# A change to a kernel

A Trainium2 kernel in raw Bass. Each change is traced through the code before it is run; then its result is given, and at the end why.

## The inputs

From the reference program:

~~~python
kernel_name = 'mk_decoder_preln_d2_seqx_r8_8fcdd1'
~~~

The reference program's inputs, by name, type and shape:

~~~text
x: float32 [2, 256, 512]
ctx_4096: float32 [2, 512, 512]
L0_xattn_x1_scale: float32 [1]
L0_xattn_x1_zp: float32 [1]
L0_xattn_x2_scale: float32 [1]
L0_xattn_x2_zp: float32 [1]
L0_ffn_w_gate: float32 [1376, 512]
L0_ffn_w_up: float32 [1376, 512]
L0_ffn_w_down: float32 [512, 1376]
L1_attn_freqs_cos: float32 [1, 64]
L1_attn_freqs_sin: float32 [1, 64]
L1_attn_wq: float32 [4096, 512]
L1_attn_wk: float32 [1024, 512]
L1_attn_wv: float32 [1024, 512]
L1_attn_wo: float32 [512, 4096]
L1_attn_k_cache: float32 [128, 32, 8, 128]
L1_attn_v_cache: float32 [128, 32, 8, 128]
L1_attn_block_idx: int32 [16]
L1_xattn_Wq: float32 [1536, 512]
L1_xattn_Wk: float32 [384, 512]
L1_xattn_Wv: float32 [384, 512]
L1_xattn_Wo: float32 [512, 1536]
L1_ffn_gate_w: float32 [512, 8]
L1_ffn_expert_w: float32 [8, 512, 512]
~~~

## The kernel

This version passes the check below. Parts that the changes do not touch are left out, as marked.

~~~python
from contextlib import ExitStack
import numpy as np
import concourse.bass as bass
from concourse import mybir
F32, BF16, U32, I32 = mybir.dt.float32, mybir.dt.bfloat16, mybir.dt.uint32, mybir.dt.int32
U16 = mybir.dt.uint16
F8, FR = mybir.dt.float8e4, mybir.dt.float32r
ALU, ACT, AX = mybir.AluOpType, mybir.ActivationFunctionType, mybir.AxisListType
P = 128
B, S, D = 2, 256, 512
TOK = B * S
RT = TOK // P
KT = D // P
CTX = 512
TOPK = int(np.log(D))
LAGS = TOPK - 1
HALF = D // 2 + 1
MX = 32
INTER = 1376
IT = -(-INTER // P)
IP = IT * P
ROUND = 1.5 * 2.0 ** 23
EXPONENT = 0x7F800000
EXPONENT16 = 0x7F80
TINY = 2.0 ** -100
# ... lines 26 to 30 left out
KK = KEYS // P
# ... lines 32 to 49 left out
FIRST_TILES = (("k", 0), ("q", 0), ("q", 1), ("k", 1), ("q", 2), ("q", 3), ("k", 2), ("k", 3))
# ... lines 51 to 53 left out
def decoder_kernel(nc, x, ctx, ctx_t, qscale, wgu, wd, dft, idft, nyq, freqs, wq1, wk1, wv1, wo1,
                   kcache, vcache, block_idx, wq2, wk2, wv2, wo2, gate_w, expert_w, out):
    es = ExitStack()
    with es:
# ... lines 58 to 61 left out
        X = sb("X", [P, RT, D])
        h_base = nc.sbuf_base
        H = sb("H", [P, RT, D])
# ... lines 65 to 68 left out
        identf = sb("identf", [P, P])
# ... lines 70 to 73 left out
        stats = sb("stats", [P, RT, 6])
        mean_var = sb("mean_var", [P, RT, 2])
        neg_mean = sb("neg_mean", [P, RT])
        parts2 = sb("parts2", [P, RT, D // 64])
        var_eps = sb("var_eps", [P, RT])
        rstd = sb("rstd", [P, RT])
# ... lines 80 to 83 left out
        dzs = sb("dzs", [P, 2])
        dconst = sb("dconst", [P, 1])
        rowsum = sb("rowsum", [P, RT])
# ... lines 87 to 97 left out
        blkinv = sb("blkinv", [P, IP // MX])
        blkscale = sb("blkscale", [P, IP // MX])
# ... lines 100 to 129 left out
        KNH = parts_at("KNH", base2 + 16384, 2048).rearrange("p (g t) -> p g t", g=KV1)
# ... lines 131 to 138 left out
        G = [at(offset, LAGS * D).rearrange("p (i f) -> p i f", i=LAGS) for offset in (23808, 38144, 0, 11520)]
        DG = [at(34048, 1024), at(21760, 512)]
        KC = at(0, 4096).rearrange("p (b g t) -> p b g t", b=NSEL, g=KV1)
        KN = at(16384, 2048).rearrange("p (g t) -> p g t", g=KV1)
# ... lines 143 to 157 left out
        idle = EV0[:, 0, CTX // P:KK, :].rearrange("p k c -> p (k c)")
# ... lines 159 to 179 left out
        HQ = at(65536, 2048, BF16).rearrange("p (r f) -> p r f", r=RT)
        IQT = at(69632, IP, BF16).rearrange("p (k t) -> p k t", k=IT)
        H8 = at(72448, D, F8)
        HQ_COPY = at(42240, 2048, BF16).rearrange("p (r f) -> p r f", r=RT)
        WGU = at(106688, KT * 2 * IP, BF16).rearrange("p (k c) -> p k c", k=KT)
        WD = at(106688 + KT * 2 * IP * 2, IT * D, BF16).rearrange("p (k o) -> p k o", k=IT)
        WQ = at(86016, 2048).rearrange("p (j k c) -> p j k c", j=GH, k=KT)
        WO = at(94208, 2048).rearrange("p (j o) -> p j o", j=GH)
        QTH = parts_at("QTH", base + 102400, 2048).rearrange("p (j t) -> p j t", j=GH)
# ... lines 189 to 207 left out
        QT = at(133120, 2048).rearrange("p (j t) -> p j t", j=GH)
        KCL = parts_at("KCL", base, 4096).rearrange("p (b g t) -> p b g t", b=NSEL, g=KV1)
        KNL = parts_at("KNL", base + 16384, 2048).rearrange("p (g t) -> p g t", g=KV1)
# ... lines 211 to 213 left out
        QTL = parts_at("QTL", base + 133120, 2048).rearrange("p (j t) -> p j t", j=GH)
        HTL = parts_at("HTL", h_base, 2048).rearrange("p (k t) -> p k t", k=KT)
        OTL = parts_at("OTL", ht_base, 2048).rearrange("p (j t) -> p j t", j=GH)
        PS = es.enter_context(nc.psum_tensor("PS", [P, 8, 512], F32))
        def bank(n):
            return PS[:, n, :]
# ... lines 220 to 228 left out
        names = """x_in qs_in dft_in freqs_in gw_in bidx_in ctxn_in ctxt_in ew_in wx_in0 wx_in1 wx_in2 wx_in3 kc_in vc_in
            wq_rounded cn_scaled cn_clipped
            vn_out0 vn_out1 vr_in v_hi v_ready pt_hi w2_in w2_hi w2_ready
            ek_in spilled kch_ready kcl_ready w_hi w_ready ht_hi ht_lo q_raw q_hi ot_hi exw_hi exw_ready
            wkv_in wk_in wo_in exw_in0 exw_in1 h2_out out_done
# ... lines 234 to 240 stand in the diff
            ot_half ot_half_hi ot_half_ev q_moved ot_moved q_psum q_cos q_ready vn_psum vn_ev
            sc_ready nmax_ready exp_done rsum_ready pn_ready pt_psum pt_out1 pt_out0 ot_psum ot_ev
            y_psum y_added
            lg_psum lg_diff lg_exp me_psum me_added""".split()
        s = {n: sem(n) for n in names}
# ... lines 246 to 252 left out
        NCH = IT
        CHUNKS = [2 * D] * NCH + [IP] * (D // P)
        CONTEXT_AT = {0: (0,), 2: (1, 2), 3: (3,), 4: (4,), 5: (5,), 6: (6,), 7: (7,), 13: (8, 9)}
        CONTEXT_LATE = ((10, 11, 12), (13, 14, 15))
# ... lines 257 to 260 left out
        def chunk_blocks(c):
            return (2, D // MX) if c < NCH else (1, IP // MX)
        def interleaved(ap, c):
            t, _ = chunk_blocks(c)
            return ap.rearrange("p (t e b) -> p t e b", t=t, e=MX)
        def tops(c):
            n, (t, _) = CHUNKS[c], chunk_blocks(c)
            half, quarter = (top_scratch[int(c >= NCH)][:, a:b] for a, b in ((0, n // 2), (n // 2, 3 * n // 4)))
            return [ap.rearrange("p (t e b) -> p t e b", t=t, e=MX >> i + 1) for i, ap in enumerate((half, quarter))]
# ... lines 270 to 272 left out
        def repeated(ap, c):
            t, b = chunk_blocks(c)
            return of_blocks(ap, c).unsqueeze(2).broadcast_to([P, t, MX, b])
# ... lines 276 to 295 left out
        def blocks(ap, n):
            return ap.rearrange("p (b e) -> p b e", e=MX)
        def spread(ap, nb):
            return ap[:, 0:nb].unsqueeze(2).broadcast_to([P, nb, MX])
        block = es.enter_context(nc.Block())
        @block.sync
        def _(sp):
            def load_chunk(c):
                if c >= 4:
                    sp.wait_ge(s["wq_rounded"], c - 3)
                dst = weight_chunk(c)
                if c < NCH:
                    src = wgu[c * 2 * P:(c + 1) * 2 * P, :].rearrange("(t p) f -> p t f", p=P)
                    dst = dst.rearrange("p (t f) -> p t f", t=2)
                else:
                    src = wd[(c - NCH) * P:(c - NCH + 1) * P, :]
                sp.dma_start(dst, src).then_inc(s[f"wx_in{c % 4}"], 16)
            load_chunk(0)
            sp.dma_start(X[:], x.rearrange("(r p) f -> p r f", p=P)).then_inc(s["x_in"], 16)
# ... lines 315 to 326 left out
            sp.wait_ge(s["h_ready"], RT)
# ... lines 328 to 330 left out
            for n in range(1, 4):
                load_chunk(n + 1)
                sp.wait_ge(s["cn_used"], n)
# ... lines 334 to 428 left out
            sp.wait_ge(s["b_psum"], RT)
# ... lines 430 to 444 left out
            sp.wait_ge(s["down_used"], RT)
# ... lines 446 to 465 left out
            for r in range(RT):
                sp.wait_ge(s["me_added"], RT * (NEXP - 1) + r + 1)
                sp.dma_start(out[r * P:(r + 1) * P, :], X[:, r, :]).then_inc(s["out_done"], 16)
            sp.wait_ge(s["out_done"], 16 * RT)
        @block.gpsimd
        def _(pool):
            pool.memset(identf[:], 0.0).then_inc(s["pool_chain"], 1)
# ... lines 473 to 485 left out
            def layer_norm(stage, halves=range(2)):
                if stage < 3:
                    pool.wait_ge(s["ln_var"], stage + 1)
                    pool.tensor_tensor(rstd[:], var_eps[:], minus_half[:], ALU.pow).then_inc(s["ln_rstd"], 1)
                    return
                for half in halves:
                    rows = slice(2 * half, 2 * half + 2)
                    pool.wait_ge(s["ln_var"], norm_steps(stage) + half + 1)
                    pool.tensor_tensor(rstd[:, rows], var_eps[:, rows], minus_half[:, rows], ALU.pow)\
                        .then_inc(s["ln_rstd"], 1)
            layer_norm(0)
            def context_quantised(n):
# ... lines 498 to 501 left out
                pool.tensor_scalar(CQ[:, n // 2, (n % 2) * 2:(n % 2) * 2 + 2, :], CN, qconst[:, 0:1], qconst[:, 1:2],
                                   ALU.mult, ALU.add).then_inc(s["cn_used"], 1)
# ... lines 504 to 508 left out
            pool.wait_ge(s["qs_ready"], 1)
# ... lines 510 to 527 left out
            def attention(first, groups, hd):
                def group(g, gg, first_group=False, last=False):
                    for u in range(UNITS):
                        pool.wait_ge(s["rsum_ready"], UNITS * gg + u + 1)
                        pool.tensor_tensor(PR[:, u % 4, :], PR[:, u % 4, :],
                                           rsum[:, u % 4:u % 4 + 1].broadcast_to([P, KEYS]),
                                           ALU.mult).then_inc(s["pn_ready"], 1)
# ... lines 535 to 567 left out
        def _(act):
            def transposed(i):
                c0 = S if i == 1 else 0
                for k in (0, 2):
                    act.wait_ge(s["ht_psum"], KT * i + k + 1)
                    act.activation(HT[:, k, c0:TOK], bank(k)[:, c0:TOK], ACT.Copy).then_inc(s["ht_act"], 1)
                if i:
                    for k in range(KT):
# ... lines 576 to 578 left out
                        act.activation(fr(HTH[:, k, :]), HT[:, k, :], ACT.Copy).then_inc(s["ht_hi"], 1)
            def squared(stage):
                act.wait_ge(s["ln_mean"], stage + 1)
# ... lines 582 to 584 left out
            def weight_hi(raw, hi, heads=1):
                act.activation(fr(hi), raw, ACT.Copy).then_inc(s["w_hi"], heads)
            def context_step(n):
                act.wait_ge(s["ectx_psum"], n + 1)
                b, m = divmod(n, 8)
                if m < 4:
                    o, i = EK0[:, m, b, 0:CTX], bank(6 + n % 2)[0:HD2, :]
                else:
                    o, i = EV0[:, b, m - 4, :], bank(6 + n % 2)[:, 0:KV2 * HD2]
                act.activation(o, i, ACT.Copy).then_inc(s["ectx_ev"], 1)
            def weight_step(w):
# ... lines 596 to 600 left out
                else:
                    d, part = divmod(w - NCH, 2)
                    k0, k1 = (0, 8) if part == 0 else (8, IT)
                    act.activation(WD[:, k0:k1, d * P:(d + 1) * P],
                                   bankb(4 + w % 2)[:, 0:(k1 - k0) * P].rearrange("p (k c) -> p k c", c=P),
                                   ACT.Copy).then_inc(s["wt_ev"], 1)
            def tap_diagonals(r):
                if r == 0:
                    act.wait_ge(s["tapw_ready"], 1)
                    act.wait_ge(s["ident"], 1)
                    act.wait_ge(s["cn_used"], 4)
# ... lines 612 to 616 left out
            def caps(c):
# ... lines 618 to 620 left out
                for cap, sign in zip(block_caps[c % 2], (1.0, -1.0)):
                    act.activation(of_blocks(cap, c), of_blocks(block_top[c % 2], c), ACT.Copy, scale=1.5 * sign)\
# ... lines 623 to 625 left out
            def context_clipped(n):
                act.wait_ge(s["cn_scaled"], n + 1)
                act.activation(CN, CN, ACT.Identity, bias=qconst[:, 2:3]).then_inc(s["act_chain"], 1)
                act.wait_ge(s["act_chain"], 2 * n + 1)
                act.activation(CN, CN, ACT.Relu, bias=qconst[:, 3:4], scale=-1.0).then_inc(s["act_chain"], 1)
                act.wait_ge(s["act_chain"], 2 * n + 2)
                act.activation(CN, CN, ACT.Relu, bias=qconst[:, 4:5], scale=-1.0).then_inc(s["cn_clipped"], 1)
# ... lines 633 to 641 left out
            for c in range(len(CHUNKS)):
# ... lines 643 to 646 left out
                for n in CONTEXT_AT.get(c, ()):
                    context_step(n)
# ... lines 649 to 657 left out
            act.wait_ge(s["dzs_ready"], 1)
            for b in range(B):
                act.wait_ge(s["csum_psum"], b + 1)
                act.activation(CSD[:, b, :], bank(4 + b), ACT.Copy, scale=dzs[:, 0:1]).then_inc(s["csum_used"], 1)
            for n in CONTEXT_LATE[0]:
                context_step(n)
            def quantised_out(r, bk, psum, ready):
                act.wait_ge(s[psum], r + 1)
# ... lines 666 to 677 stand in the diff
                if r >= 2:
                    act.wait_ge(s["sg_free"], r - 1)
                act.activation(SG[r % 2], PS[:, 0:3, :].rearrange("p a n -> p (a n)")[:, 0:IP], ACT.Silu)\
                   .then_inc(s["tanh_ready"], 1)
            def inner_transposed(r, part):
                k0, k1 = ((0, 8), (8, IT))[part]
                act.wait_ge(s["iqt_psum"], 2 * r + part + 1)
                act.activation(IQT[:, k0:k1, :],
                               bankb(6)[:, 0:(k1 - k0) * P].rearrange("p (k c) -> p k c", c=P),
                               ACT.Copy).then_inc(s["iqt_ready"], 1)
# ... lines 688 to 690 left out
            for r in range(1, RT):
                if r == RT - 1:
                    gate_tanh(1)
                quantised_out(r, 6 + r % 2, "hqt_psum", "hqt_ready")
            def new_values_out1(n):
                act.wait_ge(s["vn_psum"], n + 1)
                if n >= 2:
# ... lines 698 to 708 stand in the diff
                if r + 2 < RT:
                    gate_tanh(r + 2)
                elif r == RT - 1:
                    new_values_out1(2)
                inner_transposed(r, 1)
                if r == 0:
                    act.wait_ge(s["spilled"], 32)
                    act.wait_ge(s["kc_in"], 16 * NSEL)
                for b in ((0,), (4,), (8, 12), ())[r]:
# ... lines 718 to 723 stand in the diff
            def rope_cos(n, table):
                act.wait_ge(s["q_psum"], n + 1)
                act.wait_ge(s["q_raw"], n)
                act.activation(QTMP, bank(B_MISC), ACT.Copy, scale=table[:, 0:1]).then_inc(s["q_cos"], 1)
            def first_cos(p):
# ... lines 729 to 731 left out
                act.activation(QTMP, bank(FIRST_BANKS[p]), ACT.Copy,
                               scale=(rope_k if FIRST_TILES[p][0] == "k" else rope_q)[:, 0:1]).then_inc(s["q_cos"], 1)
            def attention(first, groups, rotated, hd, new_values_out, prepare):
                tiles = PK if first else GH
                q_out, q_hi, v_out = (Q_OUT2, Q_HI2, V_OUT2) if first else (Q_OUT, Q_HI, V_OUT)
                def queries_out(G, j):
# ... lines 738 to 740 left out
                    else:
# ... lines 742 to 744 left out
                        act.activation(QT[:, j, :], bank(B_MISC), ACT.Copy,
                                       scale=float(hd) ** -0.5).then_inc(s["q_raw"], heads_done(first, j))
                def queries_hi(G, j):
                    act.wait_ge(s["q_raw"], KPAIRS + GH * G + j + 1)
                    act.activation(fr(QTH[:, j, :]), QT[:, j, :], ACT.Copy).then_inc(s["q_hi"], heads_done(first, j))
                def head_out(G, j):
                    act.wait_ge(s["ot_psum"], GH * G + j + 1)
                    act.activation(fr(OTH[0:hd, j, :]), bank(B_OT)[0:hd, :], ACT.Copy).then_inc(s["ot_hi"], 1)
                def exps(U, slot, pair):
                    act.wait_ge(s["nmax_ready"], U + 1)
                    act.activation(PR[:, slot, :], SC[pair][:, 0:KEYS], ACT.Exp, bias=nmax[:, slot:slot + 1],
                                   accum_out=psum_exp[:, slot:slot + 1]).then_inc(s["exp_done"], 1)
                def group(g, tail, last):
                    for u in range(UNITS):
# ... lines 759 to 766 left out
                        for half in range(2):
                            act.wait_ge(s["pt_psum"], 2 * U + half + 1)
                            act.activation(fr(PTH[:, (u // 4) % 2, 3 * half:3 * half + 3, u % 4 * P:(u % 4 + 1) * P]),
                                           bank(B_PT[half])[:, 0:3 * P].rearrange("p (k c) -> p k c", k=3),
                                           ACT.Copy).then_inc(s["pt_hi"], 1)
# ... lines 772 to 785 left out
                        if not first and u == (2 if tail else 4):
                            act.wait_ge(s["vr_in"], 16 * (g + 1))
                            act.activation(fr(VSH), VS1, ACT.Copy).then_inc(s["v_hi"], 1)
                        if first and u == (3 if tail else 4):
                            for i, (a, b) in enumerate(V2_PIECES):
                                act.wait_ge(s["vr_in"], 16 * KV1 + 48 * (g - KV1) + 16 * 3)
                                act.activation(fr(VH2[:, a:b, :]), VR2[i], ACT.Copy).then_inc(s["v_hi"], 1)
# ... lines 793 to 821 left out
            def second_weights_hi():
# ... lines 823 to 826 left out
                act.activation(fr(WK2H), WK2, ACT.Copy).then_inc(s["w2_hi"], 1)
# ... lines 828 to 830 left out
            for h in range(KV2):
                act.activation(fr(EKH[:, h, :, 0:CTX]), EK[:, h, :, 0:CTX], ACT.Copy).then_inc(s["kch_ready"], 1)
            act.activation(fr(WV2H), WV2, ACT.Copy).then_inc(s["w2_hi"], 1)
            transposed(2)
            for n in range(KV2):
                act.wait_ge(s["vn_psum"], 4 + n + 1)
                act.activation(EK[:, n, :, CTX:KEYS], bank(n)[0:HD2, :].rearrange("p (b t) -> p b t", b=B),
                               ACT.Copy).then_inc(s["vn_ev"], 1)
# ... lines 839 to 846 left out
            def first_experts_hi():
                for e in range(2):
                    act.wait_ge(s[f"exw_in{e}"], 16)
                    act.activation(fr(EXWH[:, e]), EXW[:, e], ACT.Copy).then_inc(s["exw_hi"], 1)
# ... lines 851 to 854 left out
            def expert_hi(i, e):
                act.wait_ge(s[f"exw_in{e}"], 16 * (i + 1))
                act.activation(fr(EXWH[:, e]), EXW[:, e], ACT.Copy).then_inc(s["exw_hi"], 1)
# ... lines 858 to 861 left out
        def _(dve):
            chain = [0]
            def step(ins):
                chain[0] += 1
                ins.then_inc(s["dve_chain"], 1)
                dve.wait_ge(s["dve_chain"], chain[0])
            def layer_norm(stage, first=None, second=None):
                if stage < 3:
                    def summed(out):
                        step(dve.tensor_reduce(parts2[:], parts.rearrange("p r (b e) -> p r b e", e=8),
                                               AX.X, ALU.add))
                        step(dve.tensor_reduce(out, parts2[:], AX.X, ALU.add))
                    for r in range(RT):
                        ins = dve.tensor_reduce(parts[:, r, :], X[:, r, :].rearrange("p (b e) -> p b e", e=8),
                                                AX.X, ALU.add)
                    step(ins)
                    summed(mean_var[:, :, 0])
                    dve.tensor_scalar(neg_mean[:], mean_var[:, :, 0], -1.0 / D, None, ALU.mult)\
                       .then_inc(s["ln_mean"], 1)
                    step(dve.tensor_scalar(mean_var[:, :, 0], mean_var[:, :, 0], 1.0 / D, None, ALU.mult))
                    if first:
                        first()
                    for r in range(RT):
                        dve.wait_ge(s["ln_squared"], RT * stage + r + 1)
                        ins = dve.tensor_reduce(parts[:, r, :], H[:, r, :].rearrange("p (b e) -> p b e", e=8),
                                                AX.X, ALU.add)
                    step(ins)
                    summed(var_eps[:])
                    dve.tensor_scalar(var_eps[:], var_eps[:], 1.0 / D, 1e-5, ALU.mult, ALU.add)\
                       .then_inc(s["ln_var"], 1)
# ... lines 892 to 906 stand in the diff
                        ins = dve.bn_aggr(mean_var[:, i, :], stats[:, i, :])
                    step(ins)
                    dve.tensor_scalar(var_eps[:, r - 1:r + 1], mean_var[:, r - 1:r + 1, 1], 1e-5, None, ALU.add)\
                       .then_inc(s["ln_var"], 1)
            def transposed(i):
                c0 = S if i == 1 else 0
# ... lines 913 to 920 left out
            def block_scale(src, nb, down):
                step(dve.tensor_reduce(blkamax[:, 0:nb], src, AX.X, ALU.max, apply_absolute_value=True))
                a = blkamax[:, 0:nb].bitcast(U32)
                step(dve.tensor_scalar(a, a, EXPONENT, None, ALU.bitwise_and))
                step(dve.tensor_scalar(blkscale[:, 0:nb], blkamax[:, 0:nb], TINY, down, ALU.max, ALU.mult))
                step(dve.reciprocal(blkinv[:, 0:nb], blkscale[:, 0:nb]))
            def weight_exponents(c):
                dve.wait_ge(s[f"wx_in{c % 4}"], 16 * (c // 4 + 1))
                halves = weight_chunk(c).bitcast(U16).rearrange("p (n h) -> p n h", h=2)
                dve.tensor_scalar(weight_magic(c).bitcast(U16), halves[:, :, 1], EXPONENT16, None, ALU.bitwise_and)\
                   .then_inc(s["wexp_ready"], 1)
            def weight_shifted(c):
                w = weight_chunk(c)
                dve.wait_ge(s["magic_ready"], c + 1)
                dve.scalar_tensor_tensor(w, weight_magic(c), ROUND / 2, w, ALU.mult, ALU.subtract)\
                   .then_inc(s["wx_shifted"], 1)
            def weight_top(c):
# ... lines 938 to 940 left out
                dve.tensor_reduce(of_blocks(block_top[c % 2], c), tops(c)[1].rearrange("p t e b -> p t b e"),
                                  AX.X, ALU.max).then_inc(s["amax_ready"], 1)
            def weight_halves(c, i):
                src = tops(c)[0] if i else interleaved(weight_magic(c), c)
                n = MX >> i + 1
# ... lines 946 to 949 left out
                dve.tensor_tensor(tops(c)[i], src[:, :, 0:n, :], src[:, :, n:2 * n, :], ALU.max)\
                   .then_inc(s["tops_ready"], 1)
            def weight_rounded(c):
# ... lines 953 to 955 left out
                dve.scalar_tensor_tensor(WQ8[:, c % 2, 0:CHUNKS[c]], weight_magic(c), ROUND / 2, weight_chunk(c),
                                         ALU.mult, ALU.subtract).then_inc(s["wq_rounded"], 1)
            def weight_least(c):
                dve.wait_ge(s["amax_ready"], c + 1)
                dve.tensor_scalar(of_blocks(block_step[c % 2], c), of_blocks(block_top[c % 2], c), 0.25, None, ALU.mult)\
# ... lines 961 to 974 left out
            def weight_step(c, begun=False):
# ... lines 976 to 987 left out
                if ahead:
                    weight_top(c + 1)
                weight_capped(c, 1)
                if ahead:
                    weight_least(c + 1)
# ... lines 993 to 1006 stand in the diff
                else:
                    q8 = q8.rearrange("p (e b) -> p e b", e=MX)
# ... lines 1009 to 1015 stand in the diff
            weight_top(0)
            weight_least(0)
            weight_grid(0)
            dve.wait_ge(s["x_in"], 16)
            layer_norm(0, lambda: weight_shifted(0), lambda: weight_rounded(0))
            dve.wait_ge(s["qs_in"], 16)
            dve.reciprocal(inv_s[:], qs[:].rearrange("p (i c) -> p c i", c=2)[:, 0, :]).then_inc(s["qs_ready"], 1)
            transposed(0)
            def quantised_constants():
                step(dve.tensor_tensor(s12[:], qs[:, 0:1], qs[:, 2:3], ALU.mult))
                step(dve.tensor_scalar(dz[:], qs[:].rearrange("p (i c) -> p c i", c=2)[:, 1, :], -1.0, 128.0,
                                       ALU.mult, ALU.add))
                step(dve.tensor_scalar(dzs[:], dz[:], s12[:, 0:1], None, ALU.mult))
                dve.tensor_scalar(dconst[:], dzs[:, 0:1], dz[:, 1:2], float(D), ALU.mult, ALU.mult)\
                   .then_inc(s["dzs_ready"], 1)
                dve.wait_ge(s["dzs_ready"], 1)
            def rope_constants():
# ... lines 1033 to 1035 left out
                step(dve.tensor_scalar(rope_k[64:128, 1:2], cs[64:128, 1:2], -1.0, None, ALU.mult))
                step(dve.tensor_scalar(rope_q[:], rope_k[:], float(HD1) ** -0.5, None, ALU.mult))
# ... lines 1038 to 1043 left out
            for i in range(2):
                dve.tensor_tensor(SQ[:, i, :], SQ[:, i, :], SQ[:, i + 2, :], ALU.add).then_inc(s["power_ready"], 1)
# ... lines 1046 to 1057 left out
            step(dve.tensor_scalar(rowbase[:], rowbase[:], 2.0 * D, None, ALU.mult))
            dve.tensor_tensor(tapoff[:], top_at[:, :, 0:LAGS],
                              rowbase[:].unsqueeze(2).broadcast_to([P, RT, LAGS]), ALU.add)\
               .then_inc(s["off_ready"], 1)
            step(dve.tensor_reduce(tapm[:], tapv[:], AX.X, ALU.max))
            dve.tensor_tensor(tapv[:], tapv[:], tapm[:].unsqueeze(2).broadcast_to([P, RT, TOPK]), ALU.subtract)\
# ... lines 1064 to 1066 left out
            step(dve.tensor_reduce(tapm[:], tapw[:], AX.X, ALU.add))
            step(dve.reciprocal(tapm[:], tapm[:]))
            dve.tensor_tensor(tapw[:], tapw[:], tapm[:].unsqueeze(2).broadcast_to([P, RT, TOPK]), ALU.mult)\
# ... lines 1070 to 1072 left out
            for r in range(RT):
                dve.wait_ge(s["tap_psum"], r + 1)
                dve.tensor_tensor(X[:, r, :], X[:, r, :], bank(r), ALU.add).then_inc(s["tap_added"], 1)
            dve.wait_ge(s["tap_added"], RT)
            layer_norm(1, quantised_constants, rope_constants)
            dve.wait_ge(s["h_ready"], 2 * RT)
            for r in range(RT):
                h = H[:, r, :]
                step(dve.tensor_scalar(h, h, inv_s[:, 0:1], qs[:, 1:2], ALU.mult, ALU.add))
# ... lines 1082 to 1091 stand in the diff
                dve.scalar_tensor_tensor(X[:, r, :], H[:, r, :], rowsum[:, r:r + 1], X[:, r, :],
# ... lines 1093 to 1107 stand in the diff
                sg = SG[r % 2]
                dve.tensor_tensor(sg, sg, PS[:, 3:6, :].rearrange("p a n -> p (a n)")[:, 0:IP], ALU.mult)\
# ... lines 1110 to 1125 stand in the diff
                dve.scalar_tensor_tensor(dst[0:64, :], bank(bk)[64:128, :], table[64:128, 1:2], QTMP[0:64, :],
                                         ALU.mult, ALU.add)
                dve.scalar_tensor_tensor(dst[64:128, :], bank(bk)[0:64, :], table[0:64, 1:2], QTMP[64:128, :],
                                         ALU.mult, ALU.add).then_inc(s["q_raw"], 1)
            def split_rows(n, lo, raw, hi, heads=1):
                dve.wait_ge(s["q_raw"], n + 1)
# ... lines 1132 to 1134 left out
            def attention(first, groups, rotated, hd, first_rows, last_queries, prepare):
                tiles = PK if first else GH
                q_out, q_split, v_out = (Q_OUT2, Q_SPLIT2, V_OUT2) if first else (Q_OUT, Q_SPLIT, V_OUT)
                def row_max(U, slot, pair):
                    dve.wait_ge(s["sc_ready"], U + 1)
                    dve.tensor_reduce(nmax[:, slot:slot + 1], SC[pair][:, 0:KEYS], AX.X, ALU.max, negate=True)\
                       .then_inc(s["nmax_ready"], 1)
                def row_sum(U, slot):
                    dve.wait_ge(s["exp_done"], U + 1)
                    dve.reciprocal(rsum[:, slot:slot + 1], psum_exp[:, slot:slot + 1]).then_inc(s["rsum_ready"], 1)
# ... lines 1145 to 1156 left out
                def output_added(G, r, bk):
                    dve.wait_ge(s["y_psum"], RT * G + r + 1)
                    dve.tensor_tensor(X[:, r, :], X[:, r, :], bank(bk), ALU.add).then_inc(s["y_added"], 1)
# ... lines 1160 to 1220 left out
            def first_rows(p):
                kind, n = FIRST_TILES[p]
                if kind == "k":
                    dst, hi, lo = (k[:, 2 * n:2 * n + 2, :].rearrange("p g t -> p (g t)") for k in (KN, KNH, KNL))
                else:
                    dst, hi, lo = (q[:, n, :] for q in (QT, QTH, QTL))
# ... lines 1227 to 1261 left out
            for r in range(RT):
                ins = dve.max(top8[:, r, :], logit[:, r, :])
            step(ins)
            for r in range(RT):
                ins = dve.max_index(top_at[:, r, :], top8[:, r, :], logit[:, r, :])
# ... lines 1267 to 1273 left out
            for r in range(RT):
                dve.tensor_scalar(wexp[:, r, :], iota8[:], gate_at[:, r, 0:1], gate_p[:, 0, r:r + 1],
                                  ALU.is_equal, ALU.mult)
                ins = dve.tensor_scalar(wexp2[:, r, :], iota8[:], gate_at[:, r, 1:2], gate_p[:, 1, r:r + 1],
# ... lines 1278 to 1280 left out
            def two_experts(i, last):
                for e in range(2):
                    for r in range(RT):
                        dve.wait_ge(s["me_psum"], RT * (2 * i + e) + r + 1)
                        dve.scalar_tensor_tensor(X[:, r, :], bank(4 * e + r), wexp[:, r, bass.ds(2 * i + e, 1)],
                                                 X[:, r, :], ALU.mult, ALU.add).then_inc(s["me_added"], 1)
# ... lines 1287 to 1294 left out
        def _(pe):
            def transposed(i, rows=range(RT)):
                for r in rows:
                    pe.wait_ge(s["h_ready"], RT * (i and i + 2) + r + 1)
# ... lines 1299 to 1307 left out
            def context_step(n):
                b, m = divmod(n, 8)
                pe.wait_ge(s["ctxt_in"], 16 * (b + 1))
                if n >= 2:
                    pe.wait_ge(s["ectx_ev"], n - 1)
                for k in range(KT):
                    if m < 4:
                        mm = pe.matmul(bank(6 + n % 2)[0:HD2, :], EWK[:, k, m * HD2:(m + 1) * HD2], CTXT[:, k, :],
                                       start=k == 0, stop=k == KT - 1)
                    else:
                        mm = pe.matmul(bank(6 + n % 2)[:, 0:KV2 * HD2], CTXT[:, k, (m - 4) * P:(m - 3) * P],
                                       EWV[:, k, :], start=k == 0, stop=k == KT - 1)
                mm.then_inc(s["ectx_psum"], 1)
# ... lines 1321 to 1344 left out
            for n in CONTEXT_AT[0]:
                context_step(n)
            weight_step(1)
            pe.wait_ge(s["power_ready"], 2)
            for r in range(RT):
                o, rows = bank(r)[:, 0:HALF], slice(r * P, (r + 1) * P)
# ... lines 1351 to 1353 left out
            def taps(r):
                pe.wait_ge(s["dg_ready"], TOPK * (r + 1))
                pe.wait_ge(tap_in[r], 16 * LAGS)
                for k in range(TOPK):
                    src = H[:, r, :] if k == LAGS else G[r][:, k, :]
                    mm = pe.matmul(bank(r), tap_diagonal(r, k), src, start=k == 0, stop=k == LAGS)
                mm.then_inc(s["tap_psum"], 1)
            for c in range(2, len(CHUNKS)):
# ... lines 1362 to 1364 left out
                for n in CONTEXT_AT.get(c, ()):
                    context_step(n)
            pe.wait_ge(s["cn_used"], 4)
            pe.wait_ge(s["wt_ev"], steps[0])
            for b in range(B):
                for k in range(KT):
                    mm = pe.matmul(bank(4 + b), onesb[:], CQ[:, b, k, :], start=k == 0, stop=k == KT - 1)
                mm.then_inc(s["csum_psum"], 1)
            def quantised_transposed(r, bk):
                for k in range(KT):
                    mm = pe.transpose(bankb(bk)[:, k * P:(k + 1) * P], HQ[:, r, k * P:(k + 1) * P], identb[:])
                return mm
            for n in CONTEXT_LATE[0]:
# ... lines 1378 to 1386 stand in the diff
                                   start=k == 0, stop=k == KT - 1)
                mm.then_inc(s["b_psum"], 1)
            pe.wait_ge(s["b_used"], RT)
            for n in CONTEXT_LATE[1]:
                context_step(n)
            pe.wait_ge(s["ectx_ev"], 16)
            def ffn_input(r):
                pe.wait_ge(s["hq_ready"], r + 1)
# ... lines 1395 to 1414 left out
            def inner_transposed(r, part):
                if part == 0:
                    pe.wait_ge(s["iq_ready"], r + 1)
                if r or part:
                    pe.wait_ge(s["iqt_ready"], 2 * r + part)
                k0, k1 = ((0, 8), (8, IT))[part]
                for n in range(k0, k1):
# ... lines 1422 to 1432 stand in the diff
            for r in range(1, RT):
                if r == RT - 1:
                    gate(1)
                ffn_input(r)
            up(1)
            pe.wait_ge(s["hqt_ready"], RT)
# ... lines 1439 to 1647 left out
            def first_product(p):
# ... lines 1649 to 1651 left out
                elif p == 3:
                    pe.wait_ge(s["down_used"], RT)
# ... lines 1654 to 1725 left out
def tables():
# ... lines 1727 to 1733 left out
    inv = np.cos(2 * np.pi * np.outer(f, lag) / D) * np.where(f == 0, 1, 2)[:, None] / D
    nyq = (np.cos(np.pi * lag) - 1)[None, :] / D
    fwd = fwd.reshape(KT, P, KT, P).transpose(1, 0, 2, 3)
    inv = inv.reshape(2, P, HALF).transpose(1, 0, 2)
    return fwd.astype(np.float32), inv.astype(np.float32), nyq.astype(np.float32)
def kernel(**inputs):
# ... lines 1740 to 1763 left out
    fwd, inv, nyq = tables()
# ... lines 1765 to 1800 left out
~~~

## The check

Each version is built for the chip and then run in the instruction-level simulator with its race detector on. The run must end, and the outputs must be finite and agree with the reference within bounds. A version can fail by a data race, a semaphore race, a deadlock, NaN or inf, wrong values, a read of memory that it has not written, or a refusal by the build. The simulator fills memory that was never written with NaN and refuses most reads of bytes that still belong to an earlier tile. The race detector takes semaphore waits and drains, with what follows from them, as order. Queue order serves between TensorE's matmuls and transposes, except in the row-tile case below; on another engine it does not order a compute instruction's write after an earlier compute instruction's read, whatever the distance. It also counts as data races, when nothing orders them, two engines on one PSUM bank and 32-partition quadrant, reads included; two matmuls from different row tiles of one tiling mode into one bank and quadrant; and two Pool instructions in which different Q7 cores both read or both write the same 16 partitions, the cores being counted from each operand's start partition. A wait on an engine's compute instruction covers its earlier compute instructions. Most reads of SBUF or PSUM bytes last written under another tensor's name are refused, padding included.

## Change 1, to the kernel above

~~~diff
--- before.py
+++ after.py
@@ -234,7 +234,7 @@
             consts ident rowbase_done iota_done pool_chain act_chain dve_chain
             ln_stats ln_mean ln_squared ln_var ln_rstd h_ready ht_psum ht_act ht_dve
             dft_psum sq_ready power_ready corr_psum tap_diff tap_exp off_ready tapw_ready dg_ready tap_psum tap_added
-            qs_ready dzs_ready row_summed cn_used csum_psum csum_used q1_ready at_psum at_ready b_psum b_used
+            qs_ready dzs_ready row_summed row_const h_act cn_used csum_psum csum_used q1_ready at_psum at_ready b_psum b_used
             wexp_ready wx_shifted tops_ready amax_ready step_ready magic_ready caps_ready wq_capped wq8_ready wt_psum wt_ev ectx_psum ectx_ev
             ht0_psum ht0_ready hq_ready hqt_psum hqt_ready gate_psum up_psum tanh_ready up_used sg_free iq_ready iqt_psum iqt_ready
             down_psum down_used
@@ -666,12 +666,18 @@
                 act.activation(HQT[:, :, r * P:(r + 1) * P], bankb(bk)[:, 0:D].rearrange("p (k c) -> p k c", k=KT),
                                ACT.Copy).then_inc(s[ready], 1)
             for r in range(RT):
-                act.wait_ge(s["q1_ready"], r + 1)
+                quantised_out(r, r, "at_psum", "at_ready")
                 act.activation(HQ_COPY[:, r, :], HQ[:, r, :], ACT.Copy, accum_out=rowsum[:, r:r + 1]).then_inc(s["row_summed"], 1)
-                quantised_out(r, r, "at_psum", "at_ready")
             squared(2)
-            for n in CONTEXT_LATE[1]:
+            for n in CONTEXT_LATE[1][:-1]:
                 context_step(n)
+            act.wait_ge(s["ln_rstd"], 3)
+            for r in (2, 3):
+                act.activation(H[:, r, :], X[:, r, :], ACT.Identity, bias=neg_mean[:, r:r + 1]).then_inc(s["h_act"], 1)
+            for r in (2, 3):
+                act.wait_ge(s["h_act"], r - 1)
+                act.activation(H[:, r, :], H[:, r, :], ACT.Copy, scale=rstd[:, r:r + 1]).then_inc(s["h_act"], 1)
+            context_step(CONTEXT_LATE[1][-1])
             quantised_out(0, 6, "hqt_psum", "hqt_ready")
             def gate_tanh(r):
                 act.wait_ge(s["gate_psum"], r + 1)
@@ -698,11 +704,15 @@
                     act.wait_ge(s[f"vn_out{n % 2}"], 16)
                 act.activation(VNEW[:, n % 2, :], bank(4 + n % 2), ACT.Copy)\
                    .then_inc(s["vn_ev"], 1)
+            def down_out(r):
+                act.wait_ge(s["down_psum"], r + 1)
+                act.activation(X[:, r, :], bank(7), ACT.Copy).then_inc(s["down_used"], 1)
             for r in range(RT):
                 if r == RT - 1:
                     for k in range(KT):
                         act.wait_ge(s["ht0_psum"], k + 1)
                         act.activation(HT[:, k, 0:S], bank(k)[:, 0:S], ACT.Copy).then_inc(s["ht0_ready"], 1)
+                    down_out(RT - 2)
                     new_values_out1(0)
                     new_values_out1(1)
                 inner_transposed(r, 0)
@@ -718,6 +728,8 @@
                     act.activation(fr(KCH[:, b:b + 4]), KC[:, b:b + 4], ACT.Copy).then_inc(s["kch_ready"], 1)
                 act.wait_ge(wq_in[r], 16)
                 weight_hi(WQ[:, r], WQH[:, r])
+                if r != RT - 2:
+                    down_out(r)
             new_values_out1(3)
             act.wait_ge(s["consts"], 2)
             act.activation(gate_e[:], minus_half[:], ACT.Exp).then_inc(s["act_chain"], 1)
@@ -892,15 +904,15 @@
                     if second:
                         second()
                     dve.wait_ge(s["ln_rstd"], stage + 1)
-                normalised(stage, range(RT))
+                normalised(stage, range(2 if stage == 2 else RT))
             def normalised(stage, rows):
                 for r in rows:
                     if stage >= 3 and r % 2 == 0:
                         dve.wait_ge(s["ln_rstd"], norm_steps(stage) + r // 2 + 1)
                     dve.tensor_scalar(H[:, r, :], X[:, r, :], mean_var[:, r, 0:1], rstd[:, r:r + 1],
                                       ALU.subtract, ALU.mult).then_inc(s["h_ready"], 1)
-            def row_stats(stage, r):
-                dve.bn_stats(stats[:, r, :], X[:, r, :]).then_inc(s["ln_stats"], 1)
+            def row_stats(stage, r, src=None):
+                dve.bn_stats(stats[:, r, :], X[:, r, :] if src is None else src).then_inc(s["ln_stats"], 1)
                 if r % 2:
                     dve.wait_ge(s["ln_stats"], RT * (stage - 3) + r + 1)
                     for i in (r - 1, r):
@@ -993,14 +1005,16 @@
                     weight_grid(c + 1)
             def act_quant(dst, src, n, q8, natural, transposed_parts=0):
                 nb = n // MX
+                block_scale(blocks(src, n) if natural else src.rearrange("p (e b) -> p b e", e=MX), nb, 16.0)
+                return quantised_row(dst, src, n, q8, natural, blkscale[:, 0:nb], blkinv[:, 0:nb], transposed_parts)
+            def quantised_row(dst, src, n, q8, natural, scale, inv, transposed_parts=0):
+                nb = n // MX
                 if natural:
-                    block_scale(blocks(src, n), nb, 16.0)
-                    step(dve.tensor_tensor(blocks(src, n), blocks(src, n), spread(blkinv, nb), ALU.mult))
+                    step(dve.tensor_tensor(blocks(src, n), blocks(src, n),
+                                           inv.unsqueeze(2).broadcast_to([P, nb, MX]), ALU.mult))
                 else:
-                    block_scale(src.rearrange("p (e b) -> p b e", e=MX), nb, 16.0)
                     src_eb = src.rearrange("p (e b) -> p e b", e=MX)
-                    step(dve.tensor_tensor(src_eb, src_eb, blkinv[:, 0:nb].unsqueeze(1).broadcast_to([P, MX, nb]),
-                                           ALU.mult))
+                    step(dve.tensor_tensor(src_eb, src_eb, inv.unsqueeze(1).broadcast_to([P, MX, nb]), ALU.mult))
                 step(dve.tensor_scalar(q8, src, 7.5 / 64, -7.5 / 64, ALU.min, ALU.max, saturate=False))
                 if natural:
                     q8 = blocks(q8, n).rearrange("p b e -> p e b")
@@ -1009,7 +1023,7 @@
                     if transposed_parts:
                         dve.wait_ge(s["iqt_psum"], transposed_parts)
                 return dve.tensor_tensor(dst.rearrange("p (e b) -> p e b", e=MX), q8,
-                                         blkscale[:, 0:nb].unsqueeze(1).broadcast_to([P, MX, nb]), ALU.mult)
+                                         scale.unsqueeze(1).broadcast_to([P, MX, nb]), ALU.mult)
             weight_exponents(0)
             weight_halves(0, 0)
             weight_halves(0, 1)
@@ -1082,10 +1096,12 @@
                 step(dve.tensor_scalar(h, h, 0.0, 255.0, ALU.max, ALU.min))
                 dve.tensor_scalar(HQ[:, r, :], h, ROUND, -(ROUND + 128.0), ALU.add, ALU.add)\
                    .then_inc(s["q1_ready"], 1)
-            dve.wait_ge(s["row_summed"], RT)
             dve.wait_ge(s["csum_used"], B)
-            step(dve.tensor_scalar(rowsum[:], rowsum[:], dzs[:, 1:2], dconst[:, 0:1], ALU.mult, ALU.add))
             for r in range(RT):
+                dve.wait_ge(s["row_summed"], r + 1)
+                dve.tensor_scalar(rowsum[:, r:r + 1], rowsum[:, r:r + 1], dzs[:, 1:2], dconst[:, 0:1],
+                                  ALU.mult, ALU.add).then_inc(s["row_const"], 1)
+                dve.wait_ge(s["row_const"], r + 1)
                 dve.wait_ge(s["b_psum"], r + 1)
                 step(dve.scalar_tensor_tensor(H[:, r, :], bank(4 + r), s12[:, 0:1], CSD[:, r // 2, :],
                                               ALU.mult, ALU.add))
@@ -1093,15 +1109,29 @@
                                          ALU.add, ALU.add).then_inc(s["b_used"], 1)
             dve.wait_ge(s["b_used"], RT)
             layer_norm(2)
-            dve.wait_ge(s["h_ready"], 3 * RT)
-            for r in range(RT):
-                act_quant(HQ[:, r, :], H[:, r, :], D, H8, True).then_inc(s["hq_ready"], 1)
+            dve.wait_ge(s["h_ready"], 2 * RT + 2)
+            act_quant(HQ[:, 0, :], H[:, 0, :], D, H8, True).then_inc(s["hq_ready"], 1)
+            dve.wait_ge(s["hq_ready"], 1)
+            nb = D // MX
+            amax3, scale3, inv3 = (idle[:, 3 * nb * i:3 * nb * (i + 1)] for i in range(3))
+            for r in range(1, RT):
+                if r >= 2:
+                    dve.wait_ge(s["h_act"], r + 1)
+                ins = dve.tensor_reduce(amax3[:, nb * (r - 1):nb * r], blocks(H[:, r, :], D), AX.X, ALU.max,
+                                        apply_absolute_value=True)
+            dve.sem_inc(s["h_ready"], 2)
+            step(ins)
+            step(dve.tensor_scalar(amax3.bitcast(U32), amax3.bitcast(U32), EXPONENT, None, ALU.bitwise_and))
+            step(dve.tensor_scalar(scale3, amax3, TINY, 16.0, ALU.max, ALU.mult))
+            step(dve.reciprocal(inv3, scale3))
+            for r in range(1, RT):
+                of_row = slice(nb * (r - 1), nb * r)
+                quantised_row(HQ[:, r, :], H[:, r, :], D, H8, True, scale3[:, of_row], inv3[:, of_row])\
+                    .then_inc(s["hq_ready"], 1)
                 dve.wait_ge(s["hq_ready"], r + 1)
-            def down_added(r):
+            def down_stats(r):
                 dve.wait_ge(s["down_psum"], r + 1)
-                dve.tensor_tensor(X[:, r, :], X[:, r, :], bank(7), ALU.add).then_inc(s["down_used"], 1)
-                dve.wait_ge(s["down_used"], r + 1)
-                row_stats(3, r)
+                row_stats(3, r, bank(7))
             for r in range(RT):
                 dve.wait_ge(s["tanh_ready"], r + 1)
                 dve.wait_ge(s["up_psum"], r + 1)
@@ -1110,16 +1140,17 @@
                    .then_inc(s["up_used"], 1)
                 dve.wait_ge(s["up_used"], r + 1)
                 if r == RT - 1:
+                    dve.wait_ge(s["down_used"], 2)
                     normalised(3, (0, 1))
                 act_quant(IQ, sg, IP, I8, False, 2 * r).then_inc(s["iq_ready"], 1)
                 dve.sem_inc(s["sg_free"], 1)
                 if r:
-                    down_added(r - 1)
+                    down_stats(r - 1)
             for b in range(0, NSEL, 4):
                 dve.wait_ge(s["kch_ready"], b // 4 + 1)
                 dve.tensor_tensor(fr(KCL[:, b:b + 4]), KC[:, b:b + 4], KCH[:, b:b + 4], ALU.subtract)\
                     .then_inc(s["kcl_ready"], 1)
-            down_added(RT - 1)
+            down_stats(RT - 1)
             dve.wait_ge(s["down_used"], RT)
             def rotate(n, bk, dst, table):
                 dve.wait_ge(s["q_cos"], n + 1)
@@ -1378,9 +1409,13 @@
                 context_step(n)
             pe.wait_ge(s["csum_used"], B)
             pe.wait_ge(s["ectx_ev"], 16 - len(CONTEXT_LATE[1]))
-            for r in range(RT):
+            def cross_rows(r):
                 pe.wait_ge(s["q1_ready"], r + 1)
                 quantised_transposed(r, r).then_inc(s["at_psum"], 1)
+            cross_rows(0)
+            for r in range(RT):
+                if r + 1 < RT:
+                    cross_rows(r + 1)
                 pe.wait_ge(s["at_ready"], r + 1)
                 for k in range(KT):
                     mm = pe.matmul(bank(4 + r), HQT[:, k, r * P:(r + 1) * P], CQ[:, r // 2, k, :],
@@ -1422,11 +1457,13 @@
                     mm = pe.transpose(bankb(6)[:, (n - k0) * P:(n - k0 + 1) * P], IQ[:, n * P:(n + 1) * P], identb[:])
                 mm.then_inc(s["iqt_psum"], 1)
             def down(r):
-                pe.wait_ge(s["iqt_ready"], 2 * r + 2)
                 if r:
                     pe.wait_ge(s["down_used"], r)
+                    pe.wait_ge(s["ln_stats"], r)
+                pe.matmul(bank(7), identf[:], X[:, r, :], start=True, stop=False)
+                pe.wait_ge(s["iqt_ready"], 2 * r + 2)
                 for k in range(IT):
-                    mm = pe.matmul(bank(7), IQT[:, k, :], WD[:, k, :], start=k == 0, stop=k == IT - 1)
+                    mm = pe.matmul(bank(7), IQT[:, k, :], WD[:, k, :], start=False, stop=k == IT - 1)
                 mm.then_inc(s["down_psum"], 1)
             gate(0)
             up(0)
~~~

### Trace

1. The diff, hunk by hunk.
- Names: adds semaphores `row_const` and `h_act`.
- ACT cross loop: drops the `q1_ready` wait and puts `quantised_out` (banks 0..3) before the `HQ_COPY` copy. ACT now normalises `H` rows 2 and 3 on `ln_rstd`, `h_act`.
- ACT `down_out(r)`: waits `down_psum`, copies `bank(7)` to `X[:, r]`, increments `down_used`. `down_out(2)` stands at the start of trip 3.
- ACT loop end: `down_out(r)` for r = 0, 1, 3.
- DVE `layer_norm`: stage 2 normalises rows 0 and 1 only; `row_stats` takes a `src`.
- `act_quant` is split into `block_scale` and `quantised_row(scale, inv)`, two hunks.
- DVE `rowsum` is scaled per row on `row_summed` and `row_const`.
- DVE: rows 1..3 get scales in `idle`; `sem_inc(h_ready, 2)`; `down_stats` reads `bank(7)` by `bn_stats`.
- DVE: `down_used >= 2` before `normalised(3, (0, 1))`; calls renamed.
- PE: `cross_rows(r + 1)` is issued one row ahead.
- PE `down`: waits `ln_stats`, seeds `bank(7)` with `identf` times `X[:, r]`, then accumulates with `start=False`.

2. Does the `HQ_COPY` copy still follow DVE's write of `HQ[:, r]`? ACT passes `act.wait_ge(s[psum], r + 1)` on `at_psum` in `quantised_out`. PE raises `at_psum` on transposes issued after `pe.wait_ge(s["q1_ready"], r + 1)`. The dropped wait is carried by this chain for r = 0..3.

3. PE look-ahead. The order is T0, T1, wait `at_ready` 1, matmul into bank 4, T2, wait 2, bank 5, T3, wait 3, bank 6, wait 4, bank 7. Transposes write banks 1..3 while ACT reads bank r, a different bank each time. T(r+1) needs only `q1_ready`, which DVE gives before it waits on anything from this loop, so no cycle forms.

4. `rowsum` per row. DVE waits `row_summed >= r + 1`, rewrites column r in place, and waits `row_const >= r + 1` before the use as a pointer scalar. ACT's accumulator writes go to later columns, other bytes. `row_const` has one incrementer and counts 1..4.

5. ACT's normalisation of rows 2 and 3. `ln_rstd >= 3` is Pool's stage 2 increment, behind `ln_var >= 3`, behind DVE's reduces of `H` and its write of `neg_mean`. So `neg_mean`, `rstd` and the free `H` rows are all ordered. `h_act` goes 1, 2, then the waits `r - 1` = 1 and 2 precede the in-place scales, which raise it to 3 and 4. DVE waits `r + 1` = 3 and 4 before reading rows 2 and 3. The value is (x − mean)·rstd as on DVE. Whether the builder accepts `ACT.Copy` with a pointer scale is answered by `scale=dzs[:, 0:1]` in the printed `CSD` copy, the same form.

6. `h_ready`. Stages 0 and 1 give 8, stage 2 now gives 2, and DVE waits `2 * RT + 2` = 10. The `sem_inc` of 2 brings 12, so later totals are unchanged, and PE's `RT * (i and i + 2) + r + 1` = 13.. for i = 1 still names stage 3. The `sem_inc` is sequencer-only and comes after DVE's waits on `h_act` 4 and `h_ready` 10. No printed wait targets 11 or 12; waiters in the omitted lines cannot be seen.

7. `idle`. With nb = 16 the three slices take columns 0:48, 48:96, 96:144, and `of_row` covers 0:16, 16:32, 32:48. Each is written by DVE before its read, with `step` between. The size of `idle` depends on `KEYS` and `EV0`, whose lines are left out, as are its other users. `quantised_row` for rows 1..3 shares `H8`, and `hq_ready >= r + 1` is waited between rows.

8. PE `down(r)`. The first matmul has `start=True` over all 128 partitions and 512 fp32 columns, one bank, so the later `start=False` matmuls add. The overwrite of `bank(7)` for r ≥ 1 waits `down_used >= r` (ACT's read) and `ln_stats >= r` (DVE's read; stage 3 gives r + 1 after row r). Both readers of the previous row are thus behind it. `X[:, r]` is rewritten by ACT only after `down_psum >= r + 1`. For r = 0 the seed matmul now precedes the `iqt_ready` wait; the call site is left out, but `pe.wait_ge(s["hqt_ready"], RT)` is printed after `up(1)` and covers ACT's last read of bank 7 if `down(0)` follows it.

9. The two readers of `bank(7)`. Before the change one instruction, DVE's add, read it. Now there are two:
- ACT: `act.wait_ge(s["down_psum"], r + 1)`, then `act.activation(X[:, r, :], bank(7), ACT.Copy)`.
- DVE: `dve.wait_ge(s["down_psum"], r + 1)`, then `dve.bn_stats(stats[:, r, :], bank(7))`.
Both cover all 128 partitions of bank 7. Is one ordered behind the other?

10. Row 0 by hand. ACT's `down_out(0)` is at the end of trip 0, before `gate_tanh(2)` has any bearing: trip 0 issues `gate_tanh(2)` earlier than `down_out(0)`. DVE's `down_stats(0)` is at the end of its trip 1. DVE's waits before it are `tanh_ready` 2, `up_psum` 2, `up_used` 2, `iqt_psum` 2 and `down_psum` 1. `tanh_ready` 2 comes from `gate_tanh(1)`, issued before ACT's loop. `up(1)` and the transposes of row 0 precede `down(0)`, which needs `iqt_ready` 2. None carries `down_used` 1: the line `dve.wait_ge(s["down_used"], r + 1)` was removed with `down_added`. In the other direction, ACT's waits in trip 0 are `iqt_psum`, `gate_psum` 3, `spilled`, `kc_in`, `wq_in[0]` and `down_psum` 1. None depends on `ln_stats` 1, which is raised by an instruction that itself needs `down_psum` 1; the only printed cross-engine waiter on `ln_stats` 1 is `down(1)`, which also needs `down_used` 1 and so cannot precede ACT's read. The two reads are unordered.

11. Is read against read a fault? The Trainium skill, page "PSUM — Partial Sum Buffer", states that a ScalarE read and a VectorE read on one bank and quadrant at once raise a collision error and return wrong data. The check counts this as a data race, reads included. Step 10 therefore ends in a failure.

12. Later rows. For row 1, `down_stats(1)` is in DVE's trip 2, whose `tanh_ready` 3 comes from ACT's trip 0, before `down_out(1)`: unordered again. For row 3, `down_stats(3)` precedes `dve.wait_ge(s["down_used"], RT)`, so that wait comes too late. The added `down_used >= 2` in trip 3 only guards the reads of `X` rows 0 and 1.

13. Deadlock. `down_out(0)` needs `down(0)`, which needs `iqt_ready` 2 from earlier in ACT's trip 0. `down(1)` needs `ln_stats` 1 from DVE's trip 1, and `down(3)` needs `down_used` 3 from the start of ACT's trip 3. PE's order of these calls is left out; the printed lines show no cycle before row 0's reads.

14. Weighing. Steps 2 to 8 close or rest on omitted lines, with the `h_ready` increment and the size of `idle` as lesser possibilities. The missing order between ACT's copy and DVE's `bn_stats` on `bank(7)` holds on every schedule and is first met at row 0 of the down projection. The forecast is a data race of the PSUM bank-conflict kind.

Verdict before the run: it fails with a data race (chance of passing: 4 in 100).

### Result

The version failed with a data race.

~~~text
PsumBankConflict: PSUM bank conflict (core 0): Activation READ(PS) and the earlier DVE READ(PS) both use PSUM bank 7, partitions 0-31, and nothing orders them: the earlier instruction is DVE instruction #321 and engine Activation is only synchronized with DVE instructions through #313.
Prior Instruction I-3527 : DVE BNStats wait:S[down_psum]>=1 out=[dt.float32@stats_set:[[24, 128], [1, 6]]] in=[dt.float32@PS_set+3584:[[4096, 128], [1, 512]]]  update:S[ln_stats]++1
Current Instruction I-1530 : ACT Activation wait:S[down_psum]>=1 out=[dt.float32@X_set:[[2048, 128], [1, 512]]] in=[dt.float32@PS_set+3584:[[4096, 128], [1, 512]], 0, 1, 0] func=ActivationFunctionType.Copy  update:S[down_used]++1
~~~

## Trying a fix

Step 10 found it: I-1530 is ACT's copy in `down_out(0)` and I-3527 is DVE's `bn_stats` in `down_stats(0)`, both on bank 7. ACT is synchronized only through DVE #313, short of #321. Step 12 covers the later rows; `ln_stats` can order ACT second.

~~~diff
--- before.py
+++ after.py
@@ -707,4 +707,5 @@
             def down_out(r):
                 act.wait_ge(s["down_psum"], r + 1)
+                act.wait_ge(s["ln_stats"], r + 1)
                 act.activation(X[:, r, :], bank(7), ACT.Copy).then_inc(s["down_used"], 1)
             for r in range(RT):
~~~

`ln_stats` reaches r + 1 when `bn_stats` of row r completes, so every copy follows DVE's read. `down_used` then covers both readers, also for `first_product`'s wait on `RT`; the opposite order would not. The risk is a cycle: `down_stats` of rows 0 to 2 stands in DVE's trips 1 to 3, whose `tanh_ready` counts ACT raises earlier. PE's left-out loop and a later hidden fault remain lesser risks. Chance of passing: 86 in 100.

The patched version passed the check.

The run confirms that one wait orders the two reads in the check; the patched version was not run on a chip. It cures the fault and gives up the overlap of ACT's copy with DVE's `bn_stats`. "Step 12 covers the later rows" is too wide: it works out rows 1 and 3, not row 2. PE's own `ln_stats` wait in `down` now adds nothing to `down_used` and could go.

## Why change 1 failed

The check counts reads of one PSUM bank and quadrant by two engines as a race when nothing orders them. The Trainium skill, page "PSUM — Partial Sum Buffer", agrees. Before the change DVE's add in `down_added` was the bank's one reader at this stage, and `bn_stats` read `X` behind `down_used`.

A chip would be harmed when the two reads overlap in time: that page reports an error status and wrong data for colliding readers; this kernel on a chip is not run.

The trace in hindsight. Steps 9 to 11 decided it. One detail of step 10 is false: its list of ACT's waits in trip 0 leaves out `sg_free` 1, which `gate_tanh(2)` waits for, so that call does have a bearing. DVE raises `sg_free` 1 in its trip 0, before `down_stats(0)`, so the conclusion stands. Step 10 also leaned on PE's order of `gate`, `up` and `down`, which is left out; the message confirms that nothing orders the pair.

Steps 6, 7, 8 and 13 rested on left-out lines too: waiters on `h_ready` 11 or 12, the size and users of `idle`, the call site of `down(0)`, and PE's call order. The patched version keeps the `sem_inc`, `idle`, the seed matmul and PE's `ln_stats` wait unchanged and passes, so those doubts are settled for the check. The races at rows 1 and 3 in step 12 were not seen in a run; the patched version orders the two reads for every row.

To carry over. When a change gives a PSUM bank and quadrant a second reader on another engine, check that one reader is ordered behind the other's completion, by a wait of its own or through a chain of waits; a common wait on the matmul's semaphore orders both behind TensorE but not against each other, and on a chip two such reads collide if they overlap in time.
